# A change to a kernel

A Trainium2 kernel in Tile for eight cores. Each change is traced through the code before it is run; then its result is given, and at the end why.

## The inputs

From the reference program:

~~~python
kernel_name = 'mk_seq_preln_d1_jaxref_r4_509993'
~~~

The reference program's inputs, by name, type and shape, before any split over the cores:

~~~text
L0_attn_x: bfloat16 [4, 1024, 256]
L0_attn_qkv_w: bfloat16 [768, 256]
L0_attn_qkv_b: bfloat16 [768]
L0_attn_proj_w: bfloat16 [256, 256]
L0_attn_proj_b: bfloat16 [256]
L0_ffn_centroids: bfloat16 [8, 256]
L0_ffn_ln_g: bfloat16 [8, 256]
L0_ffn_ln_b: bfloat16 [8, 256]
L0_ffn_w1: bfloat16 [8, 1024, 256]
L0_ffn_b1: bfloat16 [8, 1024]
L0_ffn_w2: bfloat16 [8, 256, 1024]
L0_ffn_b2: bfloat16 [8, 256]
~~~

## The kernel

This version passes the check below. Parts that the changes do not touch are left out, as marked.

~~~python
import contextlib
import numpy as np
import concourse.bass as bass
import concourse.tile as tile
from concourse import mybir
from concourse.kernels.custom_comms.mesh import tile_mesh_allgather_device
from concourse.libnrt import PhysicalAddress, get_dma_mask_from_physical, logical_to_physical_core_id
BF = mybir.dt.bfloat16
F32 = mybir.dt.float32
I16 = mybir.dt.int16
I32 = mybir.dt.int32
ACTF = mybir.ActivationFunctionType
OP = mybir.AluOpType
AX = mybir.AxisListType
P = 128
D = 256
H = 16
S = 1024
# ... lines 19 to 21 left out
C = 64
WCOLS = 4360
GROUPS = [list(range(8))]
EPS = 1e-5
PRE = 4
SAFE = 4 * (70 / 72) ** 2
OVN = C + 0.5
# ... lines 29 to 39 left out
def _tables():
# ... lines 41 to 44 left out
    pos = np.arange(S, dtype=np.float64)
    ang = pos[:, None] * freqs[None, :]
    row = np.zeros((32, S))
# ... lines 48 to 54 left out
    capq = np.stack([
        np.concatenate([np.where(r <= 2 * c + p, 1.0, 0.0), csk[:, p::2], 2.0 * r + p], axis=1) for p in range(2)
# ... lines 57 to 78 left out
    consta = np.concatenate([ident, perm, dup], axis=1).astype(bf)
    constb = np.concatenate([upper, np.ones((P, P)), row0, lsel, off, ioe, hm], axis=1).astype(bf)
    slots = np.tile((np.arange(E)[:, None] * 256 + np.arange(C)[None, :]).reshape(1, -1), (P, 1)).astype(np.int16)
    return dict(csk=csk.astype(bf), capq=capq.astype(bf), consta=consta, constb=constb, slots=slots)
def kernel(tc: tile.TileContext, ins: dict, outs: list) -> None:
# ... lines 84 to 90 left out
    with contextlib.ExitStack() as es:
        cp = es.enter_context(tc.sbuf_pool(name="const", bufs=1))
        wk = es.enter_context(tc.sbuf_pool(name="work", bufs=2))
        pp = es.enter_context(tc.sbuf_pool(name="pexp", bufs=8))
        psS = es.enter_context(tc.psum_pool(name="psS", bufs=2))
        psO = es.enter_context(tc.psum_pool(name="psO", bufs=1))
        psM = es.enter_context(tc.psum_pool(name="psM", bufs=3))
        def sb(shape, dt, name, pool=cp, **kw):
            kw.setdefault("tag", name)
            return pool.tile(shape, dt, name=name, **kw)
        def M(shape=(P, 512), dt=F32):
            return psM.tile(list(shape), dt, name="M")
# ... lines 103 to 106 left out
        mhalf = sb([P, 4], F32, "mhalf")
        nc.vector.memset(mhalf[:], -0.5)
        xk = sb([P, 8, D], BF, "xk")
        xv = x[0].rearrange("(t p) d -> p t d", p=P)
        nc.sync.dma_start(out=xk[:, 0:4, :], in_=xv[:, 0:4, :])
        wq = sb([P, 6, D], BF, "wq")
# ... lines 113 to 119 left out
        w1n = sb([P, 8, D], BF, "w1n")
        nc.scalar.dma_start(out=w1n[:], in_=ins["L0_ffn_w1"][0].rearrange("(t p) d -> p t d", p=P))
        gb = sb([2, D], BF, "gb")
# ... lines 123 to 126 left out
        csk = sb([P, S], BF, "csk")
# ... lines 128 to 132 left out
        vb = sb([P, D], BF, "vb")
# ... lines 134 to 138 left out
        b2o = sb([P, D], BF, "b2o")
# ... lines 140 to 142 left out
        upper, ones, row0 = cb[:, 0:128], cb[:, 128:256], cb[:, 256:384]
        lsel, off, ioe = cb[:, 384:388], cb[:, 388:404], cb[:, 404:420]
        pw = sb([P, 2, D], BF, "pw")
        nc.sync.dma_start(out=pw[:], in_=ins["L0_attn_proj_w"].rearrange("(t p) d -> p t d", p=P))
        cen = sb([E, D], BF, "cen")
        nc.sync.dma_start(out=cen[:], in_=ins["L0_ffn_centroids"][:, :])
        xq = sb([P, 4, D], BF, "xq")
        nc.sync.dma_start(
            out=xq[:].unsqueeze(2),
            in_=x[0].rearrange("(t p two) d -> p t two d", t=4, p=P, two=2)[:, :, bass.ds(par, 1), :],
        )
        pb = sb([P, D], BF, "pb")
# ... lines 155 to 157 left out
        slots = sb([P, 512], I16, "slots")
        nc.sync.dma_start(out=slots[:], in_=T["slots"][:, :])
        v32 = sb([P, 8, H, 32], BF, "v32")
        xT = sb([P, 2, S], BF, "xT")
        xh = sb([P, 8, D], BF, "xh")
# ... lines 163 to 166 left out
        k32 = sb([P, 4, S], BF, "k32")
        q32 = sb([P, 4, Q], BF, "q32")
        wvT = sb([P, 2, D], BF, "wvT")
# ... lines 170 to 179 left out
        xqT = sb([P, 2, Q], BF, "xqT")
        cT = sb([P, 2, 16], BF, "cT")
        pbT = sb([P, 2], BF, "pbT")
        mv2 = sb([P, 4, 2], F32, "mv2")
        hat = sb([P, 4, D], BF, "hat")
        base = sb([P, 4, D], F32, "base", tag="xk")
        alpha = sb([P, 4], F32, "alpha")
        oh = sb([P, 4, 8], BF, "oh")
        pos = sb([P, 4], F32, "pos")
        sel = sb([P, 4, 512], BF, "sel", tag="w1n")
        selT = sb([P, 2, 4, 256], BF, "selT", tag="xh")
        xg = sb([P, 2, 2, 512], BF, "xg")
        ysb = sb([P, 2, 4, D], BF, "ysb", tag="w1r")
        cep = sb([P, 4, D], BF, "cep")
        fin = sb([P, 2, 512], BF, "fin")
        allf = sb([P, 8, 2, 512], BF, "allf")
        EN = mybir.EngineType
        def keep(n):
# ... lines 198 to 203 stand in the diff
                nc.vector.bn_stats(out=st[:], in_=xk[:, t, :])
                nc.vector.bn_aggr(out=mv[:, t, :], in_=st[:])
            r = sb([P, 4], F32, "l1_%d" % hf)
            nc.vector.tensor_scalar(out=r[:], in0=mv[:, 4 * hf:4 * hf + 4, 1], scalar1=EPS, scalar2=None, op0=OP.add)
            nc.gpsimd.tensor_tensor(out=r[:], in0=r[:], in1=mhalf[:], op=OP.pow)
            lnr[hf] = r
        lnr = {}
        def ln_xh(hf):
            r = lnr[hf]
            for tt in range(4):
                t = 4 * hf + tt
                nc.vector.tensor_scalar(out=xh[:, t, :], in0=xk[:, t, :], scalar1=mv[:, t, 0:1],
                                        scalar2=r[:, tt:tt + 1], op0=OP.subtract, op1=OP.mult)
        def ln_T(hf, d):
            ps = M((P, 512), BF)
            for tt in range(4):
                nc.tensor.transpose(out=ps[:, tt * P:(tt + 1) * P], in_=xh[:, 4 * hf + tt, d * P:(d + 1) * P],
                                    identity=ident)
# ... lines 222 to 225 left out
        def qkw(qk):
            ps2 = psS.tile([P, 2, 512], F32, name="S")
# ... lines 228 to 232 left out
        def qkbias():
            ps = M((P, 6), BF)
            nc.tensor.transpose(out=ps[:], in_=bq[:], identity=ident[0:6, 0:6])
            nc.vector.tensor_copy(out=bT[:], in_=ps[:])
            ps = M((P, 8))
# ... lines 238 to 243 left out
        def do_k(hf, g):
            ps = M()
# ... lines 246 to 248 left out
            nc.vector.scalar_tensor_tensor(out=k32[:, g, hf * 512:(hf + 1) * 512], in0=ps[:],
                                           scalar=bias[:, 1, g:g + 1], in1=csk[:, hf * 512:(hf + 1) * 512],
                                           op0=OP.add, op1=OP.mult)
        def do_q(hf, g):
            ps = M((P, 2, 256))
# ... lines 254 to 257 left out
            qt = wk.tile([P, 256], BF, name="qt")
            nc.vector.scalar_tensor_tensor(out=qt[:], in0=ps[:, 0, :], scalar=bias[:, 0, g:g + 1],
                                           in1=csq[:, hf * 256:(hf + 1) * 256], op0=OP.add, op1=OP.mult)
            qtmp[hf, g] = (ps, qt)
        def do_qdup(hf, g):
            ps, qt = qtmp.pop((hf, g))
            nc.tensor.matmul(out=ps[:, 1, :], lhsT=dup, rhs=qt[:], start=True, stop=True)
            nc.vector.tensor_copy(out=q32[:, g, hf * 256:(hf + 1) * 256], in_=ps[:, 1, :])
        def wv():
            ps = M((P, 2, D), BF)
# ... lines 268 to 272 left out
        def do_v(k2):
            ps = M((P, 2, D))
# ... lines 275 to 283 left out
        def w_small():
            ps = M((P, 12), BF)
# ... lines 286 to 291 left out
        def do_w(i):
            ps = M((P, 8, P), BF)
            pf = ps[:].rearrange("p a b -> p (a b)")
            if i < 2:
# ... lines 296 to 298 left out
                nc.vector.tensor_scalar(out=mine[:, i * 1024:(i + 1) * 1024], in0=pf, scalar1=gbT[:, i, 0:1],
                                        scalar2=None, op0=OP.mult)
# ... lines 301 to 308 left out
        def w_bias():
            ps = M((P, 8))
# ... lines 311 to 315 left out
            nc.vector.tensor_scalar(out=mine[:, 4096:4104], in0=b1p[:], scalar1=-1.0, scalar2=None, op0=OP.mult)
            ps = M((P, D))
# ... lines 318 to 322 left out
        def widths(hf, m):
            res = []
            o = 0
            for kt in (2 * m, 2 * m + 1):
                c0 = max(0, 64 * kt - 256 * hf)
                res.append((kt, c0, 256 - c0, o))
# ... lines 329 to 337 left out
        def do_s_(u):
            hf, g, m, pr = u
            res, W = widths(hf, m)
            ps = psS.tile([P, 2, 512], F32, name="S")
            for kt, c0, w, o in res:
                for jj in range(2):
                    j = 2 * pr + jj
# ... lines 345 to 349 left out
        def do_e_(u):
            hf, g, m, pr = u
            res, W = widths(hf, m)
            ps = stiles.pop(u)
            pt = pp.tile([P, 2, 512], BF, name="pt")
            nc.scalar.activation(out=pt[:, :, 0:W], in_=ps[:, :, 0:W], func=ACTF.Exp, scale=asc[:])
            if 2 * m >= 4 * hf:
                w0 = res[0][2]
                v = pt[:, :, 0:2 * w0].rearrange("p j (b c) -> p j b c", b=2)[:, :, :, 0:64]
                nc.gpsimd.tensor_tensor(out=v, in0=v,
                                        in1=cap.unsqueeze(1).unsqueeze(1).to_broadcast([P, 2, 2, 64]), op=OP.mult)
            ptiles[u] = pt
        otiles = {}
        def do_pv(hf, g, m):
            res, W = widths(hf, m)
            if m == 0:
                otiles[hf, g] = psO.tile([P, 512], F32, name="O")
            o_ = otiles[hf, g]
            nc.tensor.matmul(out=o_[:], lhsT=zero[:, 0:P], rhs=zero[:, 0:1].to_broadcast([P, 512]), start=(m == 0), stop=False,
                             skip_group_check=True)
            pts = [ptiles.pop((hf, g, m, pr)) for pr in range(2)]
            for kt, c0, w, o in res:
                for j in range(4):
                    nc.tensor.matmul(out=o_[32 * j:32 * j + 32, c0:256], lhsT=v32[:, kt, 4 * g + j, :],
                                     rhs=pts[j // 2][:, j % 2, o:o + w], start=False, stop=(kt == 4 * hf + 3),
                                     skip_group_check=True)
        ntmp = {}
        def norm_a(hf, g):
            o_ = otiles.pop((hf, g))
            oa = wk.tile([P, 256], BF, name="oa", bufs=5)
            nc.vector.tensor_copy(out=oa[:], in_=o_[:, 0:256])
            ntmp[hf, g] = oa
        def norm_b(hf, g):
            oa = ntmp[hf, g]
            ps = M((P, 2, 4))
            for qt in range(2):
                nc.tensor.matmul(out=ps[:, qt, :], lhsT=oa[:, qt * P:(qt + 1) * P], rhs=lsel, start=True, stop=True)
            rl = wk.tile([P, 2, 4], BF, name="rl")
            with nc.allow_low_precision("reciprocal of the softmax sum feeds a bf16 product"):
                nc.vector.reciprocal(out=rl[:], in_=ps[:])
            rx = wk.tile([P, 2, 4, 32], BF, name="rx")
            nc.vector.tensor_copy(out=rx[:], in_=rl[:].unsqueeze(3).to_broadcast([P, 2, 4, 32]))
            ntmp[hf, g] = (oa, rx)
        def norm_c(hf, g):
            oa, rx = ntmp.pop((hf, g))
            lb = M((P, 256))
# ... lines 396 to 398 left out
            nc.vector.tensor_tensor(out=attnT[:, g, hf * 256:(hf + 1) * 256], in0=oa[:], in1=lb[:], op=OP.mult)
        chl = sb([E, 2, D], BF, "chl")
        def prep_0():
            nc.gpsimd.tensor_copy(out=pwp[:, :, :, 0:16], in_=pw[:].rearrange("p t (h r) -> p t h r", r=16))
            sm = sb([E, 1], F32, "sm")
            nc.vector.tensor_reduce(out=sm[:], in_=cen[:], axis=AX.X, op=OP.add)
            nc.vector.tensor_scalar(out=sm[:], in0=sm[:], scalar1=1.0 / D, scalar2=None, op0=OP.mult)
            cc_ = sb([E, D], F32, "cc_")
# ... lines 407 to 409 left out
        def prep_T(dt):
            ps = M((P, 4, P), BF)
# ... lines 412 to 415 left out
        def prep_c():
            ps = M((P, 36), BF)
# ... lines 418 to 420 left out
                                        in_=chl[:, i, d * P:(d + 1) * P], identity=ident[0:8, 0:8])
            nc.tensor.transpose(out=ps[:, 32:34], in_=pbr[:], identity=ident[0:2, 0:2])
            nc.vector.tensor_copy(out=cT[:].rearrange("p a b -> p (a b)"), in_=ps[:, 0:32])
            nc.vector.tensor_copy(out=pbT[:], in_=ps[:, 32:34])
        def prep_cw():
            ps = M((P, 4, 8))
            for g in range(4):
                for i in range(4):
                    dt, hl = i // 2, i % 2
                    nc.tensor.matmul(out=ps[:, g, :],
                                     lhsT=pwp[:, dt, 4 * g:4 * g + 4, :].rearrange("p a b -> p (a b)"),
                                     rhs=cT[:, dt, hl * 8:hl * 8 + 8], start=(i == 0), stop=(i == 3))
            nc.vector.tensor_copy(out=projT[:, :, 256:264], in_=ps[:])
            nc.vector.tensor_tensor(out=projT[:, :, 264:272], in0=ps[:], in1=projT[:, :, 256:264], op=OP.subtract)
        def prep_x(d):
            ps = M((P, 4, P), BF)
            for t in range(4):
                nc.tensor.transpose(out=ps[:, t, :], in_=xq[:, t, d * P:(d + 1) * P], identity=ident)
# ... lines 439 to 449 stand in the diff
            nc.tensor.matmul(out=ps, lhsT=ident, rhs=xq[:, t, :], start=(i == 0), stop=False, skip_group_check=True)
            nc.tensor.matmul(out=ps, lhsT=row0, rhs=pb[:], start=False, stop=False, skip_group_check=True)
            for d in range(2):
                for k in range(2):
                    nc.tensor.matmul(out=af, lhsT=xqT[:, d, t * P:(t + 1) * P], rhs=cT[:, d, 8 * k:8 * k + 8],
                                     start=False, stop=False, skip_group_check=True)
                for k in range(2):
                    nc.tensor.matmul(out=af, lhsT=pbT[:, d:d + 1].to_broadcast([P, P]),
                                     rhs=cT[:, d, 8 * k:8 * k + 8], start=False, stop=False, skip_group_check=True)
        def proj_g(t, g):
            hf, i = t // 2, t % 2
            a = attnT[:, g, t * P:(t + 1) * P]
            for k in range(2):
                nc.tensor.matmul(out=aft[hf][:, i, :], lhsT=a, rhs=projT[:, g, 256 + 8 * k:264 + 8 * k], start=False,
                                 stop=(g == 3), skip_group_check=True)
            nc.tensor.matmul(out=x2t[hf][:, i, :], lhsT=a, rhs=projT[:, g, 0:256], start=False, stop=(g == 3),
                             skip_group_check=True)
        gt = {}
        iv = ioe.rearrange("p (t e) -> p t e", e=8)
        def gate_a(hf):
            ts = [2 * hf, 2 * hf + 1]
            mx = wk.tile([P, 2], F32, name="mx")
            nc.vector.tensor_reduce(out=mx[:], in_=aft[hf][:, 0:2, :], axis=AX.X, op=OP.max)
            sc = wk.tile([P, 2, 8], F32, name="sc")
            for i, t in enumerate(ts):
                nc.vector.scalar_tensor_tensor(out=sc[:, i, :], in0=aft[hf][:, i, :], scalar=mx[:, i:i + 1],
                                               in1=iv[:, i, :], op0=OP.is_ge, op1=OP.mult)
            fi = wk.tile([P, 2], F32, name="fi")
            nc.vector.tensor_reduce(out=fi[:], in_=sc[:], axis=AX.X, op=OP.max)
            o2 = oh[:, 2 * hf:2 * hf + 2, :]
            nc.vector.tensor_tensor(out=o2, in0=iv, in1=fi[:].unsqueeze(2).to_broadcast([P, 2, 8]), op=OP.is_equal)
            gt[hf] = mx
        def gate_s(hf):
            ts = [2 * hf, 2 * hf + 1]
            sts = []
            for t in ts:
                st = wk.tile([P, 6], F32, name="st")
                nc.vector.bn_stats(out=st[:], in_=x2t[hf][:, t % 2, :])
                sts.append(st)
# ... lines 489 to 501 stand in the diff
            nc.tensor.matmul(out=rk, lhsT=upper, rhs=o2, start=False, stop=False, skip_group_check=True)
            nc.tensor.matmul(out=rk[:, 1, :], lhsT=ones, rhs=oh[:, 2 * hf, :], start=False, stop=True,
                             skip_group_check=True)
            gt["rk", hf] = rk
        def gate_sel(hf):
            ts = [2 * hf, 2 * hf + 1]
            o2 = oh[:, 2 * hf:2 * hf + 2, :]
            rk = gt.pop(("rk", hf))
            p8 = wk.tile([P, 2, 8], F32, name="p8")
            nc.vector.tensor_tensor(out=p8[:], in0=rk, in1=o2, op=OP.mult)
            nc.vector.tensor_reduce(out=pos[:, 2 * hf:2 * hf + 2], in_=p8[:], axis=AX.X, op=OP.add)
            for t in ts:
                nc.vector.tensor_scalar(out=sel[:, t, :], in0=slots[:], scalar1=pos[:, t:t + 1], scalar2=None,
                                        op0=OP.is_equal)
        def gate_hat(hf):
            rh, nm = gt.pop(("rh", hf))
            t = 2 * hf
            nc.vector.tensor_scalar(out=hat[:, t, :], in0=x2t[hf][:, t % 2, :], scalar1=mv2[:, t, 0:1],
                                    scalar2=rh[:, 0:1], op0=OP.subtract, op1=OP.mult)
# ... lines 521 to 540 stand in the diff
                                    op1=OP.add)
        def gate_all(hf):
            gate_a(hf)
            gate_s(hf)
            gate_rank(hf)
# ... lines 546 to 561 stand in the diff
                for i in range(2):
                    nc.tensor.transpose(out=ps[:, pr, i * P:(i + 1) * P],
                                        in_=sel[:, 2 * hf + i, pr * P:(pr + 1) * P], identity=ident)
            if hf == 1:
                nc.scalar.copy(out=selT[:, hf], in_=ps[:])
# ... lines 567 to 615 stand in the diff
        asc = sb([P, 1], F32, "asc")
        gr = sb([P, 2], F32, "gr")
        def gram(qk):
            ps = M((P, 4, 32))
            for g in range(4):
                for j in range(4):
                    for d in range(2):
                        w = wT[:, d, qk, g * P + 32 * j:g * P + 32 * j + 32]
                        nc.tensor.matmul(out=ps[32 * j:32 * j + 32, g, :], lhsT=w, rhs=w, start=(d == 0),
                                         stop=(d == 1), skip_group_check=True)
            rs = wk.tile([P, 4], F32, name="rs")
            nc.vector.tensor_reduce(out=rs[:], in_=ps[:], axis=AX.X, op=OP.add, apply_absolute_value=True)
            b2 = wk.tile([P, 4], F32, name="b2")
            nc.gpsimd.tensor_tensor(out=b2[:], in0=bias[:, qk, :], in1=bias[:, qk, :], op=OP.mult)
            nc.gpsimd.tensor_tensor(out=rs[:], in0=rs[:], in1=b2[:], op=OP.add)
            nc.vector.tensor_reduce(out=gr[:, qk:qk + 1], in_=rs[:], axis=AX.X, op=OP.max)
        def gram_flag():
            g16 = wk.tile([P, 2], BF, name="g16")
            nc.vector.tensor_copy(out=g16[:], in_=gr[:])
            ps = M((P, 2, P))
            for qk in range(2):
                nc.tensor.matmul(out=ps[:, qk, :], lhsT=g16[:, qk:qk + 1].to_broadcast([P, P]), rhs=ident, start=True,
                                 stop=True)
            m2 = wk.tile([P, 2], F32, name="m2")
# ... lines 640 to 652 stand in the diff
            nc.gpsimd.tensor_tensor(out=fl[:, 1:2], in0=fl[:, 0:1], in1=fl[:, 1:2], op=OP.add)
            flags[hf] = fl
        def exact_attn(hf):
            qlim = wk.tile([P, 2], F32, name="qlim", bufs=1)
            for i in range(2):
                nc.vector.tensor_scalar(out=qlim[:, i:i + 1], in0=capq[:, 576:577], scalar1=256.0 * (2 * hf + i),
                                        scalar2=None, op0=OP.add)
            hm = wk.tile([P, 16], F32, name="hm", bufs=1)
            nc.vector.tensor_copy(out=hm[:], in_=cb[:, 420:436])
            sx = sb([P, S], F32, "sx", tag="xT")
            px = sb([P, S], BF, "px", tag="csk")
            pT = sb([P, 8, P], BF, "pT", tag="wT")
            mk = sb([P, S], F32, "mk", tag="w2n")
            kxa = sb([P, 1536], BF, "kxa", tag="wq")
            kx, ao = kxa[:, 0:1024], kxa[:, 1024:1536]
            qx = wk.tile([P, P], BF, name="qx", bufs=1)
            vx = wk.tile([P, 8, 32], BF, name="vx", bufs=1)
            sm4 = wk.tile([P, 4], F32, name="sm4", bufs=1)
            with tc.For_i(0, 2) as t:
                q0 = t * P + hf * 256
                nc.gpsimd.iota(mk[:], pattern=[[1, S]], base=0, channel_multiplier=0,
                               allow_small_or_imprecise_dtypes=True)
                nc.vector.tensor_scalar(out=mk[:], in0=mk[:], scalar1=qlim[:, bass.ds(t, 1)], scalar2=-4e9,
                                        op0=OP.is_gt, op1=OP.mult)
                with tc.For_i(0, 16) as h:
                    nc.vector.tensor_scalar(out=qx[:].unsqueeze(1), in0=q32[:, bass.ds(h // 4, 1), bass.ds(q0, P)],
                                            scalar1=hm[:, bass.ds(h, 1)], scalar2=None, op0=OP.mult)
                    nc.vector.tensor_copy(out=kx.unsqueeze(1), in_=k32[:, bass.ds(h // 4, 1), :])
                    nc.vector.tensor_copy(out=vx[:].unsqueeze(2), in_=v32[:, :, bass.ds(h, 1), :])
                    ps = psS.tile([P, 2, 512], F32, name="S")
                    for c in range(2):
                        nc.tensor.matmul(out=ps[:, c, :], lhsT=qx[:], rhs=kx[:, c * 512:(c + 1) * 512], start=True,
                                         stop=True)
                    nc.vector.tensor_tensor(out=sx[:], in0=ps[:].rearrange("p a b -> p (a b)"), in1=mk[:], op=OP.add)
                    nc.vector.tensor_reduce(out=sm4[:, 0:1], in_=sx[:], axis=AX.X, op=OP.max)
                    nc.vector.tensor_scalar(out=sm4[:, 1:2], in0=sm4[:, 0:1], scalar1=-0.25, scalar2=None,
                                            op0=OP.mult)
                    nc.scalar.activation(out=px[:], in_=sx[:], func=ACTF.Exp, bias=sm4[:, 1:2], scale=0.25)
                    nc.vector.tensor_reduce(out=sm4[:, 2:3], in_=px[:], axis=AX.X, op=OP.add)
                    nc.vector.reciprocal(out=sm4[:, 3:4], in_=sm4[:, 2:3])
                    nc.vector.tensor_scalar(out=px[:], in0=px[:], scalar1=sm4[:, 3:4], scalar2=None, op0=OP.mult)
                    pt_ = M((P, 8, P), BF)
                    for kt in range(8):
                        nc.tensor.transpose(out=pt_[:, kt, :], in_=px[:, kt * P:(kt + 1) * P], identity=ident)
                    nc.scalar.copy(out=pT[:], in_=pt_[:])
                    po = psO.tile([P, 32], F32, name="O")
                    for kt in range(8):
                        nc.tensor.matmul(out=po[:], lhsT=pT[:, kt, :], rhs=vx[:, kt, :], start=(kt == 0),
                                         stop=(kt == 7))
                    nc.vector.tensor_copy(out=ao[:, bass.ds(h * 32, 32)], in_=po[:])
                pa = M((P, 4, P), BF)
                for g in range(4):
# ... lines 705 to 711 stand in the diff
        def exact_ffn(hf):
            ts = (2 * hf, 2 * hf + 1)
            hT = sb([P, 2, 256], BF, "hT", tag="wq")
            acc = sb([P, 2, D], F32, "acc", tag="csk")
            nc.vector.memset(acc[:], 0.0)
            ps = M((P, 2, 256), BF)
            for d in range(2):
                for i, t in enumerate(ts):
                    nc.tensor.transpose(out=ps[:, d, i * P:(i + 1) * P], in_=hat[:, t, d * P:(d + 1) * P],
                                        identity=ident)
            nc.vector.tensor_copy(out=hT[:], in_=ps[:])
            hx = wk.tile([P, 256], BF, name="hx", bufs=1)
            nb = wk.tile([P, 1], F32, name="nb", bufs=1)
            yx = sb([P, 2, D], F32, "yx", tag="w2n")
            ohf = wk.tile([P, 2], F32, name="ohf", bufs=1)
            with tc.For_i(0, E) as e:
                nc.vector.tensor_copy(out=yx[:], in_=every[:, bass.ds(e, 1), 4104:4360].to_broadcast([P, 2, D]))
                nc.vector.tensor_copy(out=ohf[:].unsqueeze(2), in_=oh[:, ts[0]:ts[0] + 2, bass.ds(e, 1)])
                with tc.For_i(0, 8) as f:
                    def ev(o, w):
                        return every[:, bass.ds(e, 1), bass.ds(o, w)].rearrange("p a b -> p (a b)")
                    ph = M((P, 256))
                    for d in range(2):
                        nc.tensor.matmul(out=ph[:], lhsT=ev(f * P + d * 1024, P), rhs=hT[:, d, :], start=(d == 0),
                                         stop=(d == 1))
                    nc.vector.tensor_copy(out=nb[:], in_=ev(f + 4096, 1))
                    nc.vector.tensor_scalar(out=hx[:], in0=ph[:], scalar1=nb[:], scalar2=None, op0=OP.max)
                    py = M((P, 2, D))
                    for i in range(2):
                        nc.tensor.matmul(out=py[:, i, :], lhsT=hx[:, i * P:(i + 1) * P], rhs=ev(f * 256 + 2048, 256),
                                         start=True, stop=True)
                    nc.vector.tensor_tensor(out=yx[:], in0=yx[:], in1=py[:], op=OP.add)
                for i in range(2):
# ... lines 745 to 752 stand in the diff
            va = nc.values_load(fl[0:1, 1:2], engines=ENG, skip_runtime_bounds_check_because="only compared")
            with tc.If(va > 0):
                vs = nc.values_load(fl[0:1, 0:1], engines=ENG, skip_runtime_bounds_check_because="only compared")
                with tc.If(vs > 0):
                    exact_attn(hf)
                exact_ffn(hf)
        from collections import deque
        fq = deque()
        done = set()
        def add(cost, fn, *a, tag=None):
            fq.append((cost, fn, a, tag))
        def run1():
            c, fn, a, tag = fq.popleft()
            fn(*a)
            done.add(tag)
            return c
        def pump(b):
# ... lines 770 to 778 left out
        units = [(0, g, m, pr) for g in range(4) for m in range(2) for pr in range(2)]
        units += [(1, g, m, pr) for g in range(4) for m in range(4) for pr in range(2)]
        cc = es.enter_context(tc.collective(replica_groups=GROUPS, shared_outs=[every[:], allf[:]], sems=3))
        with tc.manual_schedule(engines={EN.PE, EN.Activation, EN.DVE, EN.Pool}):
# ... lines 783 to 791 left out
            ln_xh(0)
# ... lines 793 to 800 left out
            do_w(0)
# ... lines 802 to 806 left out
            do_qdup(0, 1)
            done.add(("qk", 0, 1))
            do_v(0)
            do_v(1)
            done.add("vA")
            nc.gpsimd.memset(pwp[:], 0.0)
            ln_stats(1)
            prep_0()
        with contextlib.nullcontext():
            def gath():
                inc = cc.remote_dma_broadcast_einops(every[:], mine[:], remote_sem=cc.sems[2],
                                                     repeat="R p f -> S p R f")
                cc.wait_inc(cc.sems[2], inc, acquire=[every[:]])
            def qk(hf, g):
                add(.22, do_q, hf, g)
                add(.45, do_k, hf, g)
                add(.11, do_qdup, hf, g, tag=("qk", hf, g))
# ... lines 824 to 842 stand in the diff
            add(.22, prep_T, 0)
            add(.22, prep_T, 1)
            norm(0, 2)
            add(.1, prep_c)
            add(.2, prep_x, 0)
            add(.2, prep_x, 1)
            norm(0, 3)
            add(.3, prep_cw)
            qk(1, 2)
            for t in range(2):
                add(.3, proj_pre, t)
                for gg in range(4):
                    add(.11, proj_g, t, gg)
# ... lines 856 to 862 stand in the diff
            for d in range(2):
# ... lines 864 to 870 stand in the diff
                    add(1.1, ffn2, 0, e // 2 - 1)
            pend = []
            def flush(k):
                while len(pend) > k:
                    hf, g, m = pend.pop(0)
                    if hf == 0 and g == 0:
                        need("vA")
                    if hf == 1 and g == 0 and m == 2:
                        need("vB")
                    do_pv(hf, g, m)
                    if m == (1 if hf == 0 else 3):
                        norm_a(hf, g)
                        if hf == 1 and g < 3:
                            i = min(1, len(fq))
                            fq.insert(i, (.1, norm_b, (hf, g), None))
                            fq.insert(min(i + 2, len(fq)), (.1, norm_c, (hf, g), ("norm", hf, g)))
            for n, u in enumerate(units):
                do_e(u)
                if n == 16:
                    flush(0)
                if n + 2 < len(units):
                    v = units[n + 2]
                    if v[2] == 0 and v[3] == 0 and v[:2] != (0, 0):
                        need(("qk", v[0], v[1]))
                    do_s(v)
                if u[3] == 1:
                    pend.append(u[:3])
                    flush(1)
                pump(.35)
            with tc.high_priority():
# ... lines 901 to 964 stand in the diff
                    cc.remote_dma(allf[:, rank, hf, :], fin[:, hf, :], remote_sem=cc.sems[hf], pid=pa.pnc,
                                  routing_id=pa.rid, dma_engine_mask=get_dma_mask_from_physical(arm.pa.phys, dst))
~~~

## The check

Each version is built for the chip and then run in the instruction-level simulator with its race detector on. The run must end, and the outputs must be finite and agree with the reference within bounds. A version can fail by a data race, a semaphore race, a deadlock, NaN or inf, wrong values, a read of memory that it has not written, or a refusal by the build. The simulator fills memory that was never written with NaN and refuses most reads of bytes that still belong to an earlier tile. Tile gives a tile its slot at its first write; tiles of one tag take their slots in the order in which the code first writes them, while other ready work may be reordered; a deadlock over slots is found when the kernel is built. The race detector takes semaphore waits and drains, with what follows from them, as order. Queue order serves between TensorE's matmuls and transposes, except in the row-tile case below; on another engine it does not order a compute instruction's write after an earlier compute instruction's read, whatever the distance. It also counts as data races, when nothing orders them, two engines on one PSUM bank and 32-partition quadrant, reads included; two matmuls from different row tiles of one tiling mode into one bank and quadrant; and two Pool instructions in which different Q7 cores both read or both write the same 16 partitions, the cores being counted from each operand's start partition. A wait on an engine's compute instruction covers its earlier compute instructions. Most reads of SBUF or PSUM bytes last written under another tensor's name are refused, padding included.

## Change 1, to the kernel above

~~~diff
--- before.py
+++ after.py
@@ -198,6 +198,9 @@
             ps = M()
             for _ in range(n):
                 nc.tensor.matmul(out=ps[:], lhsT=zero[:, 0:P], rhs=zero[:, 0:1].to_broadcast([P, 512]), start=True, stop=True)
+        def A(kind, shape):
+            pool = {"S": psS, "O": psO, "M": psM}[kind]
+            return pool.tile(list(shape), F32, name=kind)
         def ln_stats(hf):
             for t in range(4 * hf, 4 * hf + 4):
                 st = wk.tile([P, 6], F32, name="st")
@@ -439,11 +442,11 @@
             nc.vector.tensor_copy(out=xqT[:, d, :], in_=ps[:].rearrange("p a b -> p (a b)"))
         x2t = {}
         aft = {}
-        def proj_pre(t):
+        def proj_pre(t, exact=False):
             hf, i = t // 2, t % 2
             if i == 0:
-                x2t[hf] = M((P, 2, 256)) if hf == 0 else psS.tile([P, 2, 256], F32, name="S")
-                aft[hf] = M((P, 4, 8))
+                x2t[hf] = A("S" if exact else "M", (P, 2, 256))
+                aft[hf] = A("S" if exact else "M", (P, 5, 8))
                 nc.tensor.matmul(out=aft[hf][:, 2:4, :], lhsT=ident, rhs=off.rearrange("p (t e) -> p t e", e=8),
                                  start=True, stop=False, skip_group_check=True)
             ps, af = x2t[hf][:, i, :], aft[hf][:, i, :]
@@ -489,13 +492,23 @@
             for t, st in zip(ts, sts):
                 nc.vector.bn_aggr(out=mv2[:, t, :], in_=st[:])
             var = mv2[:, 2 * hf:2 * hf + 2, 1]
-            rh = wk.tile([P, 2], F32, name="rh")
-            nc.vector.tensor_scalar(out=rh[:], in0=var, scalar1=1.0 + EPS, scalar2=EPS * EPS, op0=OP.mult, op1=OP.add)
-            nc.gpsimd.tensor_tensor(out=rh[:], in0=rh[:], in1=mhalf[:, 0:2], op=OP.pow)
+            rh = wk.tile([P, 4], F32, name="rh")
+            nc.vector.tensor_scalar(out=rh[:, 0:2], in0=var, scalar1=1.0 + EPS, scalar2=EPS * EPS, op0=OP.mult,
+                                    op1=OP.add)
+            nc.vector.tensor_scalar(out=rh[:, 2:4], in0=var, scalar1=EPS, scalar2=None, op0=OP.add)
+            nc.gpsimd.tensor_tensor(out=rh[:], in0=rh[:], in1=mhalf[:], op=OP.pow)
             nm = wk.tile([P, 2], F32, name="nm")
-            nc.gpsimd.tensor_tensor(out=nm[:], in0=mv2[:, 2 * hf:2 * hf + 2, 0], in1=rh[:], op=OP.mult)
+            nc.gpsimd.tensor_tensor(out=nm[:], in0=mv2[:, 2 * hf:2 * hf + 2, 0], in1=rh[:, 0:2], op=OP.mult)
             nc.gpsimd.tensor_scalar(out=nm[:], in0=nm[:], scalar1=-1.0, scalar2=None, op0=OP.mult)
+            rr = rh[:, 2:4]
+            mr = wk.tile([P, 2], F32, name="mr")
+            nc.gpsimd.tensor_tensor(out=mr[:], in0=mv2[:, 2 * hf:2 * hf + 2, 0], in1=rr, op=OP.mult)
+            r1 = wk.tile([P, 2], F32, name="r1")
+            nc.gpsimd.tensor_scalar(out=r1[:], in0=rr, scalar1=1.0, scalar2=None, op0=OP.add)
+            th = wk.tile([P, 2], F32, name="th")
+            nc.gpsimd.tensor_tensor(out=th[:], in0=gt.pop(hf)[:], in1=rr, op=OP.mult)
             gt["rh", hf] = rh, nm
+            gt["base", hf] = r1, mr, th
         def gate_rank(hf):
             o2 = oh[:, 2 * hf:2 * hf + 2, :]
             rk = aft[hf][:, 2:4, :]
@@ -521,20 +534,9 @@
             nc.scalar.activation(out=hat[:, t + 1, :], in_=x2t[hf][:, 1, :], func=ACTF.Identity,
                                  bias=nm[:, 1:2], scale=rh[:, 1:2])
         def gate_base(hf):
-            ts = [2 * hf, 2 * hf + 1]
-            mx = gt.pop(hf)
-            var = mv2[:, 2 * hf:2 * hf + 2, 1]
-            rr = wk.tile([P, 2], F32, name="rr")
-            nc.gpsimd.tensor_scalar(out=rr[:], in0=var, scalar1=EPS, scalar2=None, op0=OP.add)
-            nc.gpsimd.tensor_tensor(out=rr[:], in0=rr[:], in1=mhalf[:, 0:2], op=OP.pow)
-            th = wk.tile([P, 2], F32, name="th")
-            nc.gpsimd.tensor_tensor(out=th[:], in0=mx[:], in1=rr[:], op=OP.mult)
-            mr = wk.tile([P, 2], F32, name="mr")
-            nc.gpsimd.tensor_tensor(out=mr[:], in0=mv2[:, 2 * hf:2 * hf + 2, 0], in1=rr[:], op=OP.mult)
-            r1 = wk.tile([P, 2], F32, name="r1")
-            nc.gpsimd.tensor_scalar(out=r1[:], in0=rr[:], scalar1=1.0, scalar2=None, op0=OP.add)
-            for i, t in enumerate(ts):
-                nc.vector.tensor_scalar(out=base[:, t, :], in0=x2t[hf][:, t % 2, :], scalar1=r1[:, i:i + 1],
+            r1, mr, th = gt.pop(("base", hf))
+            for i, t in enumerate((2 * hf, 2 * hf + 1)):
+                nc.vector.tensor_scalar(out=base[:, t, :], in0=x2t[hf][:, i, :], scalar1=r1[:, i:i + 1],
                                         scalar2=mr[:, i:i + 1], op0=OP.mult, op1=OP.subtract)
             nc.scalar.activation(out=th[:], in_=th[:], func=ACTF.Tanh, scale=0.5)
             nc.gpsimd.tensor_scalar(out=alpha[:, 2 * hf:2 * hf + 2], in0=th[:], scalar1=0.5, scalar2=0.5, op0=OP.mult,
@@ -546,16 +548,22 @@
             gate_sel(hf)
             gate_hat(hf)
             gate_base(hf)
-        def gather(hf, d):
-            ps = M()
+        def gather_mm(hf, d, kind="M"):
+            ps = A(kind, (P, 512))
             for i in range(2):
                 t = 2 * hf + i
                 nc.tensor.matmul(out=ps[:], lhsT=hat[:, t, d * P:(d + 1) * P], rhs=sel[:, t, :],
                                  start=(i == 0), stop=(i == 1))
+            gt["g", hf, d] = ps
+        def gather_ev(hf, d):
+            ps = gt.pop(("g", hf, d))
             if hf == 1 and d == 1:
                 nc.scalar.copy(out=xg[:, hf, d, :], in_=ps[:])
             else:
                 nc.vector.tensor_copy(out=xg[:, hf, d, :], in_=ps[:])
+        def gather(hf, d):
+            gather_mm(hf, d)
+            gather_ev(hf, d)
         def mkselT(hf):
             ps = psM.tile([P, 4, 256], BF, name="M")
             for pr in range(4):
@@ -567,49 +575,59 @@
             else:
                 nc.vector.tensor_copy(out=selT[:, hf], in_=ps[:])
         hts = {}
-        def ffn1(hf, e):
-            if hf == 1 and e % 2 == 1:
-                ps = psS.tile([P, 8, C], F32, name="S")
-            else:
-                ps = M((P, 8, C))
+        def ffn1_mm(hf, e, kind="M"):
+            ps = A(kind, (P, 8, C))
             for f in range(8):
                 for d in range(2):
                     nc.tensor.matmul(out=ps[:, f, :],
                                      lhsT=every[:, e, d * 1024 + f * P:d * 1024 + (f + 1) * P],
                                      rhs=xg[:, hf, d, e * C:(e + 1) * C], start=(d == 0), stop=(d == 1))
+            hts[hf, e] = ps
+        def ffn1_ev(hf, e):
+            ps = hts[hf, e]
             ht = wk.tile([P, 8, C], BF, name="ht", bufs=4)
             nc.vector.tensor_tensor(out=ht[:], in0=ps[:],
                                     in1=every[:, e, 4096:4104].unsqueeze(2).to_broadcast([P, 8, C]), op=OP.max)
             hts[hf, e] = ht
-        def ffn2(hf, pr):
-            ps = psO.tile([P, D], F32, name="O") if hf == 1 else M((P, D))
+        def ffn1(hf, e, kind="M"):
+            ffn1_mm(hf, e, kind)
+            ffn1_ev(hf, e)
+        def ffn2_mm(hf, pr, kind="M"):
+            ps = A(kind, (P, D))
             h2 = [hts.pop((hf, 2 * pr + i)) for i in range(2)]
             for f in range(8):
                 for i in range(2):
                     nc.tensor.matmul(out=ps[64 * i:64 * i + 64, :], lhsT=h2[i][:, f, :],
                                      rhs=every[:, 2 * pr + i, 2048 + f * 256:2048 + (f + 1) * 256],
                                      start=(f == 0), stop=(f == 7), skip_group_check=True)
+            gt["y", hf, pr] = ps
+        def ffn2_ev(hf, pr):
+            ps = gt.pop(("y", hf, pr))
             nc.vector.tensor_tensor(out=ysb[:, hf, pr, :], in0=ps[:], in1=cep[:, pr, :], op=OP.add)
+        def ffn2(hf, pr, kind="M"):
+            ffn2_mm(hf, pr, kind)
+            ffn2_ev(hf, pr)
         def mkcep():
             ev = every[:, :, 4104:4360].rearrange("p (r two) d -> p two r d", two=2)
             for i in range(2):
                 nc.vector.tensor_copy(out=cep[64 * i:64 * i + 64], in_=ev[64 * i:64 * i + 64, i])
-        def combine(hf, i):
-            t = 2 * hf + i
-            ps = M((P, D))
-            for pr in range(4):
-                nc.tensor.matmul(out=ps[:], lhsT=selT[:, hf, pr, i * P:(i + 1) * P], rhs=ysb[:, hf, pr, :],
+        cps = {}
+        def comb_mm(hf, pr):
+            if pr == 0:
+                cps[hf] = [M((P, D)) for _ in range(2)]
+            for i in range(2):
+                nc.tensor.matmul(out=cps[hf][i][:], lhsT=selT[:, hf, pr, i * P:(i + 1) * P], rhs=ysb[:, hf, pr, :],
                                  start=(pr == 0), stop=(pr == 3))
-            nc.vector.scalar_tensor_tensor(out=fin[:, hf, i * D:(i + 1) * D], in0=ps[:], scalar=alpha[:, t:t + 1],
-                                           in1=base[:, t, :], op0=OP.mult, op1=OP.add)
-        def store(hf):
-            ov = out.rearrange("b (t q two) d -> b q two t d", t=4, q=P, two=2)
-            for b in range(4):
-                for p2 in range(2):
-                    c = 2 * b + p2
-                    src = fin[:, hf, :] if c == 0 else allf[:, c, hf, :]
-                    eng = nc.sync
-                    eng.dma_start(out=ov[b][:, p2, 2 * hf:2 * hf + 2, :],
+        def comb_ev(hf):
+            for i in range(2):
+                t = 2 * hf + i
+                nc.vector.scalar_tensor_tensor(out=fin[:, hf, i * D:(i + 1) * D], in0=cps[hf][i][:],
+                                               scalar=alpha[:, t:t + 1], in1=base[:, t, :], op0=OP.mult, op1=OP.add)
+        ov = out.rearrange("b (t q two) d -> b q two t d", t=4, q=P, two=2)
+        def store(hf, cs):
+            for c in cs:
+                src = fin[:, hf, :] if c == 0 else allf[:, c, hf, :]
+                nc.sync.dma_start(out=ov[c // 2][:, c % 2, 2 * hf:2 * hf + 2, :],
                                   in_=src.rearrange("p (t d) -> p t d", t=2))
         flags = {}
         atf = sb([P, 1], F32, "atf")
@@ -640,13 +658,13 @@
             nc.vector.tensor_reduce(out=m2[:], in_=ps[:], axis=AX.X, op=OP.max)
             nc.vector.tensor_tensor(out=atf[:], in0=m2[:, 0:1], in1=m2[:, 1:2], op=OP.mult)
             nc.vector.tensor_scalar(out=asc[:], in0=atf[:], scalar1=SAFE, scalar2=0.25, op0=OP.is_le, op1=OP.mult)
+        def check_mm(hf):
+            for i in range(2):
+                nc.tensor.matmul(out=aft[hf][0:1, 4, :], lhsT=ones[:, 0:1], rhs=oh[:, 2 * hf + i, :], start=False,
+                                 stop=(i == 1), skip_group_check=True)
         def check(hf):
-            ps = M((P, 8))
-            for i in range(2):
-                nc.tensor.matmul(out=ps[0:1, :], lhsT=ones[:, 0:1], rhs=oh[:, 2 * hf + i, :], start=(i == 0),
-                                 stop=(i == 1))
             mn = wk.tile([1, 1], F32, name="mn")
-            nc.vector.tensor_reduce(out=mn[:], in_=ps[0:1, :], axis=AX.X, op=OP.max)
+            nc.vector.tensor_reduce(out=mn[:], in_=aft[hf][0:1, 4, :], axis=AX.X, op=OP.max)
             fl = wk.tile([1, 2], I32, name="fl")
             nc.gpsimd.tensor_scalar(out=fl[:, 0:1], in0=asc[0:1, :], scalar1=0.125, scalar2=None, op0=OP.is_lt)
             nc.gpsimd.tensor_scalar(out=fl[:, 1:2], in0=mn[:], scalar1=OVN, scalar2=None, op0=OP.is_gt)
@@ -705,7 +723,7 @@
                     nc.tensor.transpose(out=pa[:, g, :], in_=ao[:, g * P:(g + 1) * P], identity=ident)
                 nc.vector.tensor_copy(out=attnT[:, :, bass.ds(q0, P)], in_=pa[:])
             for t in (2 * hf, 2 * hf + 1):
-                proj_pre(t)
+                proj_pre(t, True)
                 for g in range(4):
                     proj_g(t, g)
             gate_all(hf)
@@ -745,8 +763,9 @@
                     nc.vector.scalar_tensor_tensor(out=acc[:, i, :], in0=yx[:, i, :], scalar=ohf[:, i:i + 1],
                                                    in1=acc[:, i, :], op0=OP.mult, op1=OP.add)
             for i, t in enumerate(ts):
-                nc.vector.scalar_tensor_tensor(out=fin[:, hf, i * D:(i + 1) * D], in0=acc[:, i, :],
-                                               scalar=alpha[:, t:t + 1], in1=base[:, t, :], op0=OP.mult, op1=OP.add)
+                nc.vector.scalar_tensor_tensor(out=base[:, t, :], in0=acc[:, i, :], scalar=alpha[:, t:t + 1],
+                                               in1=base[:, t, :], op0=OP.mult, op1=OP.add)
+            nc.vector.memset(alpha[:, ts[0]:ts[0] + 2], 0.0)
         def guard(hf):
             fl = flags.pop(hf)
             ENG = [EN.PE, EN.Activation, EN.DVE, EN.Pool, EN.SP]
@@ -824,19 +843,19 @@
             def norm(hf, g):
                 add(.1, norm_b, hf, g)
                 add(.1, norm_c, hf, g, tag=("norm", hf, g))
+            add(.45, do_w, 1)
+            add(.45, do_w, 2)
+            add(.45, do_w, 3)
             qk(0, 2)
-            add(.45, do_w, 1)
+            add(.5, w_bias)
+            add(0., ln_xh, 1)
             qk(0, 3)
-            add(0., ln_xh, 1)
+            add(.0, gath)
             add(.22, ln_T, 1, 0)
             add(.22, ln_T, 1, 1)
-            add(.45, do_w, 2)
             qk(1, 0)
-            add(.45, do_w, 3)
             add(.3, do_v, 2)
             add(.3, do_v, 3, tag="vB")
-            add(.5, w_bias)
-            add(.0, gath)
             norm(0, 0)
             qk(1, 1)
             norm(0, 1)
@@ -856,7 +875,9 @@
             add(.4, gate_a, 0)
             add(.0, gate_s, 0)
             add(.1, gate_rank, 0)
+            add(.0, check_mm, 0)
             add(.0, gate_sel, 0)
+            add(.0, check, 0)
             add(.0, gate_hat, 0)
             add(.0, gate_base, 0)
             qk(1, 3)
@@ -864,7 +885,6 @@
                 add(.43, gather, 0, d)
             add(.43, mkselT, 0)
             add(0., mkcep)
-            add(0., check, 0)
             for e in range(PRE):
                 add(.53, ffn1, 0, e)
                 if e % 2 and e > 2:
@@ -901,64 +921,78 @@
                 flush(0)
             while fq:
                 run1()
-        rest = []
-        for e in range(PRE, 8):
-            rest.append((ffn1, 0, e))
-            if e % 2 and e > 2:
-                rest.append((ffn2, 0, e // 2 - 1))
-        rest += [(ffn2, 0, 3), (combine, 0, 0), (combine, 0, 1)]
-        def fill(n=1):
-            for _ in range(n):
-                if rest:
-                    f, *a = rest.pop(0)
-                    f(*a)
-        with tc.manual_schedule(engines={EN.PE, EN.Activation, EN.DVE, EN.Pool}):
             for t in (2, 3):
                 proj_pre(t)
                 for gg in range(3):
                     proj_g(t, gg)
+        with tc.manual_schedule(engines={EN.PE, EN.Activation, EN.DVE, EN.Pool}):
             norm_b(1, 3)
-            fill()
             norm_c(1, 3)
-            fill()
+            guard(0)
             for t in (2, 3):
                 proj_g(t, 3)
+            ffn1_mm(0, 4, "S")
             gate_a(1)
+            gate_rank(1)
+            check_mm(1)
+            ffn1_mm(0, 5, "S")
             gate_s(1)
-            fill()
-            gate_rank(1)
             gate_sel(1)
-            fill()
+            ffn1_ev(0, 4)
+            ffn2_mm(0, 1, "O")
             gate_hat(1)
-            fill()
-            for d in range(2):
-                gather(1, d)
-            fill(2)
-            ffn1(1, 0)
+            ffn1_ev(0, 5)
+            gather_mm(1, 0, "M")
+            ffn2_ev(0, 1)
+            gather_mm(1, 1, "O")
+            gather_ev(1, 0)
+            gather_ev(1, 1)
+            ffn2_mm(0, 2, "M")
+            ffn1_mm(0, 6, "S")
+            check(1)
             gate_base(1)
-            ffn1(1, 1)
-            fill(99)
+            ffn2_ev(0, 2)
+            ffn1_ev(0, 6)
+            ffn1_mm(0, 7, "S")
+            ffn1_ev(0, 7)
+            ffn1_mm(1, 0, "S")
+            ffn1_mm(1, 1, "S")
+            ffn1_ev(1, 0)
+            ffn1_ev(1, 1)
+            ffn2_mm(0, 3, "O")
+            ffn2_ev(0, 3)
             mkselT(1)
-            check(1)
-            guard(0)
+            ffn1_mm(1, 2, "S")
             for pr in range(4):
+                comb_mm(0, pr)
+            comb_ev(0)
+            ffn1_ev(1, 2)
+            ffn1_mm(1, 3, "S")
+            ffn1_ev(1, 3)
+            ffn2_mm(1, 0, "O")
+            ffn2_ev(1, 0)
+            guard(1)
+            ks = {4: "S", 5: "S", 6: "M", 7: "S"}
+            for pr in range(1, 4):
                 if pr < 3:
-                    ffn1(1, 2 * pr + 2)
-                    ffn1(1, 2 * pr + 3)
-                ffn2(1, pr)
-            combine(1, 0)
-            combine(1, 1)
-            guard(1)
+                    for e in (2 * pr + 2, 2 * pr + 3):
+                        ffn1(1, e, ks[e])
+                ffn2_mm(1, pr, "O")
+                comb_mm(1, pr - 1)
+                ffn2_ev(1, pr)
+            comb_mm(1, 3)
+            comb_ev(1)
         for hf in range(2):
             for arm in tc.SwitchCoreId([EN.Pool, EN.SP], n=128):
                 rank = arm.logical % 8
                 if rank == 0:
+                    store(hf, [0])
                     n = 0
                     for r in range(1, 8):
                         src = logical_to_physical_core_id(arm.logical + r)
                         n += get_dma_mask_from_physical(src, arm.pa.phys).bit_count()
                     cc.wait_inc(cc.sems[hf], n, acquire=[allf[:, :, hf, :]])
-                    store(hf)
+                    store(hf, range(1, 8))
                 else:
                     dst = logical_to_physical_core_id(arm.logical - rank)
                     pa = PhysicalAddress.from_phys(dst)
~~~

### Trace

1. Hunks in order.
- `A(kind, shape)`: allocates an F32 PSUM tile from psS, psO or psM under the same name and tag as before.
- `proj_pre(t, exact)`: x2t[1] moves from S to M; the exact path uses S for both tiles; aft grows from (P,4,8) to (P,5,8).
- `gate_s`/`gate_base`: rh becomes [P,4]; r1, mr and th are made in gate_s and passed through `gt["base", hf]`.
- gather, ffn1, ffn2 and combine split into `_mm` and `_ev`; combine runs over two M tiles in `cps`.
- `store(hf, cs)`: takes a list of cores.
- `check_mm` writes aft row 4; `check` reads it.
- exact_ffn: result goes into base, and alpha is zeroed.
- Queue: do_w, w_bias, ln_xh(1) and gath move up; check(0) moves before gate_base(0).
- Tail: proj_pre(2,3) leaves the manual block; guard(0) comes before the second half's gates; a new fixed order; `store(hf, [0])` comes before the wait.

2. PSUM space. S is `[P, 2, 512]` F32, 4 KiB, two banks, times 2 slots = 4 banks. O is 1 bank and M is 3, so all 8 are taken. Every tile from `A` fits its tag: (P,8,64) is 2048 bytes, (P,512) is 2048, (P,5,8) is 160. No matmul output crosses a bank.

3. Row 4 of aft. Does `start=False` on `aft[hf][0:1, 4, :]` add onto stale data? The tile's first matmul is `out=aft[hf][:, 2:4, :], ... start=True`, with 128 output partitions. The Trainium skill's PSUM page says such a matmul clears the bits of the whole bank on the quadrants written, so columns 32 to 39 have clear bits. No matmul before check_mm names those columns. The i=0 matmul overwrites and sets the bits; i=1 adds. The reader takes only partition 0, the one written. All these matmuls contract 128 partitions, so no second row tile arises. The count is right.

4. Bank conflicts on aft. check_mm(0) stands between gate_rank and gate_sel: PE writes the bank that DVE reads in gate_a, gate_sel and check. The tile is one tensor, and Tile serializes accesses by two engines to one bank of it. This closes for hf=1 too, where check_mm(1) follows gate_rank(1).

5. Gate scalars. `rh[:, 0:2]` and `rh[:, 2:4]` are both written by DVE before the Pool pow over four columns with `mhalf[:]`, which is [P,4]. gate_hat still reads rh columns 0 and 1. th takes `gt.pop(hf)`, set by gate_a, which precedes gate_s on all three paths: queue, tail and gate_all. All Pool operands are in SBUF and start at partition 0. In gate_base, `x2t[hf][:, i, :]` equals the old `t % 2`. Values match the removed lines: rr = (var+EPS)^-0.5, r1 = rr+1, mr = mean·rr, th = mx·rr.

6. x2t[0] and aft[0] hold two of three from proj_pre(0), x2t[0] to gate_base(0) and aft[0] to check(0). Would a do_q/do_k pair need two more? do_q keeps ps until do_qdup, so it would; but qk(1,2) is queued before `add(.3, proj_pre, t)` and qk(1,3) after `add(.0, gate_base, 0)`. norm_b and norm_c inserted between take one M at a time. Now check(0) needs no M and releases aft sooner. Lines 856 to 862 are left out and unchanged.

7. Queue moves. do_w(1..3), then w_bias, then gath: gath still follows every do_w and w_bias, the printed writers of `mine`. ln_xh(1) precedes ln_T(1,·), and ln_stats(1) is in the earlier block. Tag successors sel (w1n), ysb (w1r) and selT (xh) are first written later, at the gates and FFN.

8. M slots in the tail. proj_pre(2) takes two: x2t[1] and aft[1]. norm_b(1,3) takes the third, read by the reciprocal and freed; norm_c takes it next. guard(0): exact_attn uses pt_, then pa; exact_ffn uses ps, then ph, then py. ph is last read by the hx line before py's first write, so one slot serves each in turn. Can the exact proj_pre starve? It uses the two S slots, and the score tiles are finished. Then gather_mm(1,0,"M") takes the third, evacuated before ffn2_mm(0,2,"M"). check(1) and gate_base(1) free the other two. mkselT(1) takes one; `cps[0]` takes two. After comb_ev(0) all are free for guard(1). `cps[1]` takes two and ffn1(1,6,"M") the third. No more than three.

9. S slots: (0,4) and (0,5) live; ev(0,4) and ev(0,5) come before (0,6); ev(0,6) precedes (0,7); (1,0) and (1,1) follow ev(0,7); (1,2) and (1,3) follow their predecessors' ev. O: ffn2_mm(0,1), then `ffn2_ev(0, 1)` before `gather_mm(1, 1, "O")`, whose ACT copy comes before ffn2_mm(0,3,"O"). In the last loop each ffn2_ev precedes the next ffn2_mm.

10. ht, bufs=4. Entering, ffn2(0,0) has consumed 0 and 1, so 2 and 3 live. ev(0,4) makes three; ffn2_mm(0,1) frees two. After ffn2_mm(0,2): 6, 7, then (1,0), (1,1) make four; ffn2_mm(0,3) frees two before ev(1,2). (1,2),(1,3) make four; ffn2_mm(1,0) frees two. pr=1: 2,3,4,5 make four; pr=2: 4,5,6,7; pr=3 adds none. Never five.

11. Engine order cycle? PE at gather_mm(1,0) waits on hat and sel. DVE before those holds ev(0,4), which needs only ffn1_mm(0,4), earlier on PE. PE's ffn2_mm(0,1) needs ht 2 and 3. ev(0,5) and ffn2_ev(0,1) also have earlier PE producers. `gather_mm(1, 1, "O")` waits for ffn2_ev(0,1), whose matmuls come earlier. In the last loop comb_mm(1,pr-1) reads ysb written by the previous ffn2_ev. No instruction waits on a later one.

12. guard(0) moved up. Do its tag reuses hit live tiles? sx/xT, px/csk, pT/wT, mk/w2n, kxa/wq: their printed readers are projection, gram and do_w work, all drained by `while fq: run1()`. q32, k32 and v32 keep their own tags. flags[0] is set by check(0) in the queue. `every` is acquired in gath before. Rebinding x2t[0] and aft[0] harms nothing, since no later line reads them.

13. Exact result. base becomes acc·alpha+base, then alpha is zero, so comb_ev gives cps·0+base, provided cps is finite. For hf=0, comb_ev(0) comes after guard(0). For hf=1, guard(1) follows gate_base(1) and precedes comb_ev(1). Lines 745 to 752 lie partly outside the diff and are unchanged.

14. Combine and store. `cps[hf][i]` sums pr 0 to 3 in its own bank, start at 0, stop at 3. comb_ev has one PSUM tensor, one SBUF tensor and a pointer scalar. `ov[c // 2][:, c % 2]` equals the old (b, p2); all eight c are stored once. fin needs no remote wait, so `store(hf, [0])` is ordered by its local writer; allf is still read after `cc.wait_inc`. Counts on sems[hf] do not change.

15. Weighing. No fault was found. The riskiest new access is check's read of `aft[hf][0:1, 4, :]`, closed by the `start=True` clear of the bank and check_mm's write of exactly those columns. The second is M with two tiles held across guard(0), closed by the one-at-a-time use inside. What remains open is the builder's handling of tiles live across the conditional, on which no printed line shows trouble. The forecast is a pass.

Verdict before the run: it passes the check (chance of passing: 77 in 100).

### Result

The version deadlocked.

~~~text
concourse.bass_interp.DeadlockException: Deadlock detected!
Tile M_1670 (needed by I-1609, BassTileConditionalBlock from kernel.py::773) is waiting for a slot of tag 'M' (without tag= or offset=, a tile's tag is its name) of pool 'psM' (bufs=3); only 2 of that tag's slots are held (by M_1548, M_1549), but this control-flow block can't start until as many are free as its body uses.
If the tiles on a line above must be live at the same time, raise bufs= for their tag or give some of them another tag.
Core 0, ins I-1836, InstMatmult from kernel.py::466 deadlocked waiting for instruction I-1609, BassTileConditionalBlock from kernel.py::773 to start in instruction I-1836
Core 0, ins I-1837, InstMatmult from kernel.py::466 deadlocked waiting for instruction I-1836, InstMatmult from kernel.py::466 to start in instruction I-1837
Core 0, ins I-1838, InstMatmult from kernel.py::468 deadlocked waiting for instruction I-1837, InstMatmult from kernel.py::466 to start in instruction I-1838
Core 0, ins I-1839, InstMatmult from kernel.py::466 deadlocked waiting for instruction I-1837, InstMatmult from kernel.py::466 to start in instruction I-1839
Core 0, ins I-1839, InstMatmult from kernel.py::466 deadlocked waiting for instruction I-1838, InstMatmult from kernel.py::468 to start in instruction I-1839
Core 0, ins I-1841, InstMatmult from kernel.py::468 deadlocked waiting for instruction I-1840, InstMatmult from kernel.py::466 to start in instruction I-1841
Core 0, ins I-1841, InstMatmult from kernel.py::468 deadlocked waiting for instruction I-1838, InstMatmult from kernel.py::468 to start in instruction I-1841
Core 0, ins I-1843, InstMatmult from kernel.py::582 deadlocked waiting for instruction I-1699, InstMatmult from /op
~~~

## Trying a fix

The message says that the conditional block of line 773 needs M_1670 but cannot start until as many 'M' slots are free as its body uses, while M_1548 and M_1549 hold two of three. Those are x2t[1] and aft[1], taken by `proj_pre(2)`. They stay live until gate_base(1) and check(1), and `proj_g(t, 3)` (line 466, I-1836) stands after `guard(0)` and waits for I-1609. One free slot is too few, although the body's tiles may follow one another. The change's line `guard(0)` between the two parts of the projection set it off; the message is cut at I-1843. A repair must start the block with no M tile live. Moving it ahead of `proj_pre(2)` does that and keeps it early. At guard(1) the printed M tiles are all released.

~~~diff
--- before.py
+++ after.py
@@ -922,4 +922,6 @@
             while fq:
                 run1()
+            with tc.manual_schedule(engines={EN.PE, EN.Activation, EN.DVE, EN.Pool}):
+                guard(0)
             for t in (2, 3):
                 proj_pre(t)
@@ -929,5 +931,4 @@
             norm_b(1, 3)
             norm_c(1, 3)
-            guard(0)
             for t in (2, 3):
                 proj_g(t, 3)
~~~

Once the queue is empty, x2t[0] and aft[0] have had their last readers and every other M tile is evacuated, so all three slots can come free before the block; x2t[1] and aft[1] follow it. norm_b(1,3) and norm_c(1,3) now come later, but they touch only the second half of attnT. The new risks are the small manual block ahead of scheduled code and a slot fault further down the tail; the recount there stays within three. Chance of passing: 80 in 100.

The patched version passed the check.

The run confirms that the build succeeds and the check passes with `guard(0)` ahead of `proj_pre(2)`; the patched version was not run on a chip. The patch cures the fault for the check. The try's sentence that a repair must start the block with no M tile live is stricter than the message: the block needs as many free M slots as its body uses, and that number is printed only as more than the one then free. It gives up the early start of the second half's projection ahead of the guard. The separate manual block was not tested alone. By the slot counts, `guard(0)` could also stand after `mkselT(1)` and before `ffn1_mm(1, 2, "S")`; that order was not run.

## Why change 1 failed

The rule that decides the case comes from the message: a control-flow block starts only when as many slots of a tag are free as its body uses for the tiles that it allocates itself. The body's need is not printed as a number, but the block could not start with one slot free, so it exceeds one.

In the passing kernel `guard(0)` came after `gate_base(1)` and `mkselT(1)`. There `x2t[1]` was an S tile, `aft[1]` had been read for the last time in `gate_sel(1)`, and `check` had its own M tile.

On a chip. The build stops while the instructions are being ordered, so no program exists and nothing reaches a chip.

The trace in hindsight. Step 8 went wrong: "one slot serves each in turn", and so "No more than three". It counted slots inside `guard` by tile lifetime, as if the block's instructions were placed one at a time. It assumed that one free slot would let the block begin; no line was cited for that. Tile schedules everything inside an `If` as one unit, so the question was what the whole body needs before it starts.

The printed order showed the danger: the body allocates M at five places, `pt_`, `pa`, `ps`, `ph` and `py`, and `guard(0)` stood where step 8 itself had two M tiles live.

Step 11's "No instruction waits on a later one" is false too. It traced engine data waits and left out the block's wait for slots. Step 15 named the held M tiles as a risk and closed it on the same unproved count.

Step 6's "releases aft sooner" is false as well: the passing kernel last read `aft[0]` in `gate_sel(0)`, and `check(0)` now reads it after that, so the tile is held longer. Two remarks on printed lines are also wrong, though the deadlock does not turn on them. Lines 856 to 862 (step 6) are not left out but stand in the diff, with the `check_mm` and `check` entries added among them. Lines 745 to 752 (step 13) stand whole in the diff, and the statement that wrote `fin` there is replaced.

To carry over. When a control-flow block is placed or moved, count for each tag its body uses the slots held at its start by tiles that the body does not use and whose last uses come after it, and see that the rest are as many as the body uses. Do not take the body's peak of live tiles as its need: the block waits for all the slots it uses before it starts.
